# A change to a kernel

A Trainium2 kernel in raw Bass. Each change is traced through the code before it is run; then its result is given, and at the end why.

## The inputs

From the reference program:

~~~python
kernel_name = 'mk_prb_d1_jaxref_r4_eef77a'
_drawn_inputs = setup_inputs
def setup_inputs(seed: int=0):
    np.random.seed(seed)
    _w = jnp.asarray
    def _L0_attn_setup():
        import jax, jax.numpy as jnp
        import numpy as np
        B, T, D, H = (2, 512, 256, 16)
        DH = D // H
        ROPE_BASE = 10000.0
        def _rope(Xh, cos, sin):
            x0 = Xh[..., 0::2]
            x1 = Xh[..., 1::2]
            r0 = cos * x0 - sin * x1
            r1 = sin * x0 + cos * x1
            return jnp.stack((r0, r1), axis=-1).reshape(Xh.shape)
        key = jax.random.key(seed)
        ks = jax.random.split(key, 5)
        s = 1.0 / np.sqrt(D)
        return {'X': jax.random.normal(ks[0], (B, T, D), dtype=jnp.float32), 'W_q': jax.random.normal(ks[1], (D, D), dtype=jnp.float32) * s, 'W_k': jax.random.normal(ks[2], (D, D), dtype=jnp.float32) * s, 'W_v': jax.random.normal(ks[3], (D, D), dtype=jnp.float32) * s, 'W_o': jax.random.normal(ks[4], (D, D), dtype=jnp.float32) * s}
    _L0_attn_in = _L0_attn_setup()
    def _L0_ffn_setup():
        import jax, jax.numpy as jnp
        import numpy as np
        FP8_E4M3_MAX = 448.0
        def fake_quant_fp8(t):
            amax = jnp.max(jnp.abs(t))
            scale = FP8_E4M3_MAX / jnp.maximum(amax, 1e-12)
            q = (t * scale).astype(jnp.float8_e4m3fn).astype(jnp.float32)
            return q / scale
        key = jax.random.key(seed)
        k1, k2, k3 = jax.random.split(key, 3)
        d_in, d_out = (256, 256)
        x = jax.random.normal(k1, (4, 2048, d_in), dtype=jnp.float32)
        weight = jax.random.normal(k2, (d_out, d_in), dtype=jnp.float32) * (1.0 / np.sqrt(d_in))
        bias = jax.random.normal(k3, (d_out,), dtype=jnp.float32) * 0.01
        return {'x': x, 'weight': weight, 'bias': bias}
    _L0_ffn_in = _L0_ffn_setup()
    _d = {'L0_attn_X': _L0_attn_in['X'], 'L0_attn_W_q': _L0_attn_in['W_q'], 'L0_attn_W_k': _L0_attn_in['W_k'], 'L0_attn_W_v': _L0_attn_in['W_v'], 'L0_attn_W_o': _L0_attn_in['W_o'], 'L0_ffn_weight': _L0_ffn_in['weight'], 'L0_ffn_bias': _L0_ffn_in['bias']}
    _x0 = _d['L0_attn_X']
    _d['L0_attn_X'] = jax.random.normal(jax.random.fold_in(jax.random.key(seed), 1), (8, 512, 256), dtype=_x0.dtype)
    del _x0
    return _d
def setup_inputs(seed=0):
    import zlib
    import numpy as np
    out = dict(_drawn_inputs(seed))
    spreads = {}
    factors = {'L0_ffn_bias': 8.0}
    for name, (base, spread) in spreads.items():
        noise = np.random.default_rng([zlib.crc32(name.encode()), seed]).standard_normal(out[name].shape)
        drawn = base * np.exp(spread * noise) if base else spread * noise
        out[name] = jnp.asarray(drawn.astype(out[name].dtype))
    for name, factor in factors.items():
        out[name] = (out[name] * factor).astype(out[name].dtype)
    return out
~~~

## The kernel

This version passes the check below. Parts that the changes do not touch are left out, as marked.

~~~python
from contextlib import ExitStack
import numpy as np
import concourse.bass as bass
from concourse import mybir
F32 = mybir.dt.float32
BF16 = mybir.dt.bfloat16
F32R = mybir.dt.float32r
F16 = mybir.dt.float16
U32 = mybir.dt.uint32
ALU = mybir.AluOpType
ACT = mybir.ActivationFunctionType
AX = mybir.AxisListType
P = 128
NB, T, D = 8, 512, 256
H, DH = 16, 16
J = DH // 2
NQ = T // P
NC = D // P
HG = 4
NG = H // HG
SLOTS = 5 * NG
LEAD = 10
PAIR = 2 * T
SCALE = float(DH) ** -0.5
EPS = 1e-5
FP8_MAX = 448.0
NEG = -3.0e38
Q_PARTS = ((0,), (0, 1))
K_PARTS = ((0, 1), (0,))
HALF_STACK = 16 * (len(Q_PARTS) + len(K_PARTS))
ROWS = 3 * DH
HALF, HH = P // 2, H // 2
VW = DH + 1
SHIFT = 2
ONE_EXP, RANGE_EXP = 15, 4
MAX_BANKS = [[(0, 3, 0)], [(0, 0, 0), (0, 2, P)], [(1, 3, 0)], [(1, 0, 0), (1, 2, P)], [(0, 1, 0), (1, 1, 2 * P)]]
BANKS = H // 2 * len(MAX_BANKS)
ITEMS = H * NQ
ITEMS_UP_TO = [sum(len(MAX_BANKS[i % len(MAX_BANKS)]) for i in range(f + 1)) for f in range(BANKS)]
assert BANKS == 2 * SLOTS and ITEMS_UP_TO[-1] == ITEMS
OFFSETS = {("v", 0): -18, ("v", 1): -15, ("mt", 0): -4, ("mt", 1): 1, ("mt", 2): 6, ("mt", 3): 11,
# ... lines 42 to 44 left out
LAST_BUT_TWO = {("fin", 2): 42, ("fin", 3): 45}
LAST_BUT_ONE = {("at", 1): 30, ("fin", 0): 31, ("fin", 1): 32, ("fin", 2): 33, ("fin", 3): 34}
LAST_TURN, LAST_C0 = (12, 14, 19), 15
SPREAD = [(15, "spread", 0, 0), (17, "spread", 0, 1)]
EARLY = {("qk", 1, 0): -LEAD - 1, ("qk", 1, 1): -LEAD - 1, ("qk", 1, 2): -9, ("qk", 1, 3): -8, ("v", 0, 0): -2, ("v", 0, 1): -1, ("v", 1, 0): 0, ("v", 1, 1): 2}
CHAIN = {("rotate", 0): -27, ("high", 0): -24, ("low", 0): -23, ("write", 0): -21, ("rotate", 1): -21, ("high", 1): -19,
         ("low", 1): -18, ("write", 1): -16, ("read", 0, 0): -19, ("read", 0, 1): -15, ("read", 1, 0): -12,
         ("read", 1, 1): -7}
EARLY_CHAIN = {("rotate", 0): -10, ("high", 0): -9, ("low", 0): -8, ("write", 0): -7, ("rotate", 1): -7, ("high", 1): -6,
               ("low", 1): -5, ("write", 1): -2, ("read", 0, 0): -5, ("read", 0, 1): 0, ("read", 1, 0): 4,
               ("read", 1, 1): 5}
TURN_SLOT = {2: -10, 3: -8, 4: -7, 5: -6, 6: -4, 7: -3}
BUSY = {slot: 8 for slot in (4, 5, 7)}
FILL = {slot: 14 for slot in (-9, -6)}
LARGEST_SLOT = (0, 2, 4, 5, 7, 8, 9, 11)
DVE_STATS, ACT_STATS = (0, 1, 2, 3, 6, 7), (4, 5)
def schedule():
    order = {key: i for i, key in enumerate(OFFSETS)}
    items = [(EARLY.get((kind, n, k), SLOTS * n + (LAST_BUT_ONE.get((kind, k), off) if n == NB - 2 else LAST_BUT_TWO.get((kind, k), off) if n == NB - 3 else off)),
              order[kind, k], kind, n, k)
             for (kind, k), off in OFFSETS.items() for n in range(NB) if (kind, n) != ("qk", 0)]
    items += [(slot, len(order), kind, n, k) for slot, kind, n, k in SPREAD]
    items += [(slot, len(order), "busy", slot, count) for slot, count in BUSY.items()]
    return [(slot, kind, n, k) for slot, _, kind, n, k in sorted(items) if n < NB - 1 or kind not in ("o", "at", "fin")]
SHARED = schedule()
SHARED_BANK = {item[1:]: i % 2 for i, item in enumerate(SHARED)}
FIRST_SLOT, END_SLOT = -LEAD - 1, SLOTS * NB + 3
HALVES = 2 * SLOTS
ST_BANK = [i % 2 for i in range(HALVES)]
ST_BEFORE = [i - 2 for i in range(HALVES)]
def shared_at(slot, *kinds):
    return [item[1:] for item in SHARED if item[0] == slot and item[1] in kinds]
def exponent_slot(slot):
    n, s = divmod(slot, SLOTS)
    return (n, s) if 0 <= n < NB else None
def maximum_slot(slot):
    return exponent_slot(slot + LEAD)
def batch_at(slot, offset, first=0):
    n, rest = divmod(slot - offset, SLOTS)
    return n if rest == 0 and first <= n < NB else None
def chain_at(slot, *step):
    if slot == EARLY_CHAIN[step]:
        return 1
    return batch_at(slot, CHAIN[step], 2)
def residual_at(slot, loop, last, last_but_one=None):
    for n in range(NB):
        if slot == SLOTS * n + (last if n == NB - 1 else last_but_one or loop if n == NB - 2 else loop):
            return n
    return None
QUANT_STEPS = ("qv", "qe", "qc", "qw", "xq")
def quant_at(slot, step):
    k = QUANT_STEPS.index(step)
    first, last, loop = (25, 26, 27, 28, 30), (10, 11, 12, 13, 15), (11, 13, 14, 24, 26)
    return [n for n in range(NB) if SLOTS * n + (first if n == 0 else last if n == NB - 1 else loop)[k] == slot]
def wait_past(eng, sem, count):
    if not (isinstance(count, int) and count <= 0):
        eng.wait_ge(sem, count)
def unit_parts(u, half):
    if u < 2:
        return [(2 * u + half, 0, 0)]
    if u < 4:
        return [(2 * (u - 2) + half, 3, 0), (2 * (u - 2) + half, 1, P)]
    return [(2 * half + i, 2, 2 * P * i) for i in range(2)]
def attention_ffn_block(nc, x, wq, wk, wv, wo, wf, bias, cos, sin, out):
    with ExitStack() as ctx:
        def sb(name, shape, dt=F32):
            return ctx.enter_context(nc.sbuf_tensor(name, shape, dt))
        def pb(name, shape):
            return ctx.enter_context(nc.psum_tensor(name, shape, F32))
        def sem(name):
            return ctx.enter_context(nc.semaphore(name))
# ... lines 116 to 126 left out
        xnT = sb("xnT", [P, NB, NC, T])
# ... lines 128 to 149 left out
        rstd = sb("rstd", [P, NB, NQ])
        shift_x = sb("shift_x", [P, NB, NQ])
# ... lines 152 to 172 left out
        def xq_of(n):
            return xq[:, n % 2]
        def residual_of(n):
            return x_res[:, n % 2]
        def q_rows(n, h, rows, cols):
            lo = HALF * (h // HH)
            return q_st[lo:lo + rows, n % 2, h % HH, cols]
        def k_rows(n, h, rows, cols):
            lo = HALF * (h // HH)
            return k_st[lo:lo + rows, n % 2, h % HH, cols]
        def x_of(n):
            return xnT[:, n].rearrange("p c (u d) -> p (c u) d", d=D)
        wq_sb, wk_sb = [prob[2][:, i * NC * D:(i + 1) * NC * D].rearrange("p (c r m) -> p c r m", c=NC, r=2)
# ... lines 186 to 194 left out
        turn_ps = (st_ps[0], o_ps)
        w_max_ps = st_ps[1]
        qk_dram = nc.dram_tensor("qk_parts", [2, 2, 2, 2, J, H, T], F16, kind="Internal").ap()
# ... lines 198 to 202 left out
        parts_out = [sem(f"parts_out{w}") for w in range(2)]
# ... lines 204 to 208 left out
        consts = sem("consts")
        ln_stat = sem("ln_stat")
        ln_agg = sem("ln_agg")
        ln_ve = sem("ln_ve")
        ln_rstd = sem("ln_rstd")
        ln_sum = sem("ln_sum")
        ln_mean = sem("ln_mean")
        ln_square = sem("ln_square")
        ln_var = sem("ln_var")
        xn_done = sem("xn_done")
        xn_turned = sem("xn_turned")
        xnT_copied = sem("xnT_copied")
        amax_done = sem("amax_done")
        wquant = sem("wquant")
        wf_scaled = sem("wf_scaled")
        qw_exp = sem("qw_exp")
        w_high = sem("w_high")
        w_split = sem("w_split")
        wv_high = sem("wv_high")
        wv_split = sem("wv_split")
# ... lines 229 to 252 left out
        rotated = [sem(f"rotated{w}") for w in range(2)]
# ... lines 254 to 263 left out
        def halves(n):
            return [(0, 1), (1, 2)] if n == 0 else [(0, 2)]
        def rotate(eng, n, w):
            eng.wait_ge(roped, 4 * n + 2 * w + 2)
            wait_past(eng, low_done[w], 2 * n)
            eng.tensor_tensor(rot[:, w, 0], prod[:, w, 0], prod[:, w, 2], ALU.subtract).then_inc(rotated[w], 1)
            eng.tensor_tensor(rot[:, w, 1], prod[:, w, 1], prod[:, w, 3], ALU.add).then_inc(rotated[w], 1)
        def low(eng, n, w):
            for a, z in halves(n):
                eng.wait_ge(rotated[w], 2 * n + z)
                eng.wait_ge(hi_done[w], 2 * n + z)
                eng.tensor_tensor(parts[:, w, 1, a:z, :], rot[:, w, a:z], parts[:, w, 0, a:z, :],
                                  ALU.subtract).then_inc(low_done[w], z - a)
        block = ctx.enter_context(nc.Block())
        @block.sync
        def _(eng):
            def load_x(n):
                eng.dma_start(x_of(n), x[n].rearrange("(n p) d -> p n d", p=P)).then_inc(x_in[n], 16)
            def write_parts(n, w):
                eng.wait_ge(low_done[w], 2 * n + 2)
                eng.dma_start(qk_dram[n % 2, w].rearrange("t r j h n -> (j h) (t r) n"),
                              parts[:, w].rearrange("p t r n -> p (t r) n")).then_inc(parts_out[w], 16)
            def write_first(w):
                for t, (done, out_) in enumerate(((hi_done, early_out), (low_done, parts_out))):
                    eng.wait_ge(done[w], 2)
                    eng.dma_start(qk_dram[0, w].rearrange("t r j h n -> (j h) t r n")[:, t],
                                  parts[:, w, t]).then_inc(out_[w], 16)
            def read_stack(n, w, i, heads_of=None, done=None):
                eng.wait_ge(parts_out[w], 16 * (n + 1))
                if n == 0:
                    eng.wait_ge(early_out[w], 16)
                if n >= 2:
                    eng.wait_ge(st_full, HALVES * (n - 2) + HALVES // 2 * (i + 1))
                dst, runs = ((q_st, Q_PARTS), (k_st, K_PARTS))[w]
                src = qk_dram[n % 2, w].rearrange("t r j h n -> (t r j) h n")
                heads_of, done = heads_of or slice(H // 2 * i, H // 2 * (i + 1)), done or stack_in[i]
                row, at = HALF * i, slice(heads_of.start - HH * i, heads_of.stop - HH * i)
                for run_ in runs:
                    rows = DH * len(run_)
                    eng.dma_start(dst[row:row + rows, n % 2, at, :],
                                  src[DH * run_[0]:DH * run_[0] + rows, heads_of, :]).then_inc(done, 16)
                    row += rows
            def shift_rows(n, g):
                c = NG * n + g
                eng.wait_ge(shift_done, c + 1)
                row, at = HALF * (g * HG // HH) + ROWS, g * HG % HH
                for t in range(SHIFT):
                    eng.dma_start(q_st[row + t:row + t + 1, n % 2, at:at + HG, :],
                                  shift[:, t, :]).then_inc(shift_in[c % 2], 16)
            def load_residual(n):
                wait_past(eng, y_out, 16 * (n - 1))
                eng.dma_start(residual_of(n), x[n].rearrange("(n p) d -> p n d", p=P)).then_inc(res_in, 16)
            def store(n):
                to = out[n].rearrange("(n p) d -> p n d", p=P)
                if n < NB - 1:
                    eng.wait_ge(fin_done, 4 * n + 4)
                    eng.dma_start(to, residual_of(n)).then_inc(y_out, 16)
                else:
                    for qb in range(NQ):
                        eng.wait_ge(fin_done, 4 * n + 2 + qb + 1)
                        eng.dma_start(to[:, qb, :], residual_of(n)[:, qb, :]).then_inc(y_out, 16)
# ... lines 325 to 364 left out
        def _(eng):
            eng.memset(ident[:, :], 0.0).then_inc(consts, 1)
            eng.memset(half[:, :], -0.5).then_inc(consts, 1)
            eng.memset(causal[:, :], 0.0).then_inc(consts, 1)
            eng.memset(ones2[:, :], 1.0).then_inc(consts, 1)
            eng.wait_ge(consts, 4)
            eng.affine_select(out=ident[:, :], in_=ident[:, :], compare_op=ALU.not_equal, fill=1.0,
                              base=0, pattern=[[-1, P]], channel_multiplier=1).then_inc(consts, 1)
            eng.affine_select(out=causal[:, T - P:T], in_=causal[:, T - P:T], compare_op=ALU.is_ge, fill=NEG,
                              base=0, pattern=[[-1, P]], channel_multiplier=1).then_inc(consts, 1)
            def mean_of_sum(i):
                eng.wait_ge(ln_sum, NQ * (i + 1))
                eng.tensor_scalar(nmean[:, ACT_STATS[i], :], sums[:, i, :], -1.0 / D, None, ALU.mult).then_inc(ln_mean, 1)
            def invert(n):
                if n in ACT_STATS:
                    i = ACT_STATS.index(n)
                    eng.wait_ge(ln_square, NQ * (i + 1))
                    eng.tensor_scalar(ve[:, n, :], squares[:, i, :], 1.0 / D, EPS, ALU.mult, ALU.add).then_inc(ln_var, 1)
                    eng.wait_ge(ln_var, i + 1)
                else:
                    eng.wait_ge(ln_ve, 2 * (DVE_STATS.index(n) + 1))
                eng.tensor_tensor(rstd[:, n, :], ve[:, n, :], half[:, :], ALU.pow).then_inc(ln_rstd, 1)
                eng.wait_ge(ln_rstd, 2 * n + 1)
                eng.tensor_tensor(shift_x[:, n, :], nmean[:, n, :], rstd[:, n, :], ALU.mult).then_inc(ln_rstd, 1)
            def fill_ones(par):
                eng.memset(k_st[:, par, :, :].rearrange("p h t -> p (h t)").bitcast(F32),
                           float(np.array([2.0 ** ONE_EXP] * 2, np.float16).view(np.float32)[0])).then_inc(consts, 1)
            def split_weights(w):
                parts_of, raw = ((w_parts[0], wq_sb), (w_parts[1], wk_sb))[w]
                eng.wait_ge(w_high, w + 1)
                eng.tensor_tensor(parts_of[:, 1], raw, parts_of[:, 0].bitcast(F32), ALU.subtract).then_inc(w_split, 1)
            def split_x(n):
                eng.wait_ge(x_high, n)
                wait_past(eng, full["qk"], 4 * n if n > 1 else 0)
                wait_past(eng, full["v"], 2 * n if n > 1 else 0)
                eng.tensor_tensor(x_parts[:, 1], xnT[:, n], x_parts[:, 0].bitcast(F32), ALU.subtract)\
                   .then_inc(x_split, 1)
# ... lines 402 to 410 left out
                eng.wait_ge(exp_done, HALVES * n + 2 * (s + 1))
                eng.sem_inc(mask_begun)
                eng.affine_select(out=ap, in_=ap, compare_op=ALU.is_ge, fill=0.0, base=0,
                                  pattern=pat, channel_multiplier=-1).then_inc(masked, 1)
            nw = NC * D
            eng.wait_ge(consts, 6)
            fill_ones(0)
            eng.wait_ge(consts, 7)
            invert(0)
            eng.wait_ge(ln_rstd, 2)
            fill_ones(1)
            eng.wait_ge(consts, 8)
            invert(1)
            eng.wait_ge(ln_rstd, 4)
            split_weights(0)
            eng.wait_ge(w_split, 1)
            split_weights(1)
            eng.wait_ge(w_split, 2)
            eng.memset(v_sb[:, :, :, :, :], 1.0).then_inc(consts, 1)
            eng.wait_ge(consts, 9)
            for i in range(len(ACT_STATS)):
                mean_of_sum(i)
            eng.wait_ge(low_done[1], 2)
            split_x(1)
            invert(2)
            invert(3)
            for slot in range(FIRST_SLOT, END_SLOT):
                at = exponent_slot(slot)
                n = batch_at(slot, -32, 2)
                if n is not None:
                    split_x(n)
                if at is not None:
                    mask(*at)
                if slot == -1:
# ... lines 445 to 458 left out
                if slot == 22:
                    eng.wait_ge(wquant, 8)
                    eng.tensor_tensor(qv[:, 0:nw], qv[:, 0:nw], qe[:, 0:nw], ALU.add).then_inc(wquant, 1)
                    eng.wait_ge(wquant, 9)
                    eng.tensor_tensor(wf_q[:, :, :].rearrange("p c n -> p (c n)"), qv[:, 0:nw], qe[:, 0:nw],
                                      ALU.subtract).then_inc(wquant, 1)
                for n in quant_at(slot, "qw"):
                    eng.wait_ge(qc_done, n + 1)
                    eng.tensor_tensor(qv[:, :], qv[:, :], qe[:, :], ALU.add).then_inc(qw_done, 1)
                for n in quant_at(slot, "xq"):
                    eng.wait_ge(qw_done, n + 1)
# ... lines 470 to 479 left out
        def _(eng):
            def statistics(*batches):
                for n in batches:
                    eng.wait_ge(x_in[n], 16)
                    for t in range(NQ):
                        eng.bn_stats(stats[:, n, t, :], x_of(n)[:, t, :]).then_inc(ln_stat, 1)
                for n in batches:
                    eng.wait_ge(ln_stat, NQ * (DVE_STATS.index(n) + 1))
                    eng.sem_inc(agg_begun)
                    for t in range(NQ):
                        eng.bn_aggr(mv_b[:, n, t, :], stats[:, n, t, :]).then_inc(ln_agg, 1)
                for n in batches:
                    eng.wait_ge(ln_agg, NQ * (DVE_STATS.index(n) + 1))
                    eng.tensor_scalar(ve[:, n, :], mv_b[:, n, :, 1], EPS, None, ALU.add).then_inc(ln_ve, 1)
                    eng.tensor_scalar(nmean[:, n, :], mv_b[:, n, :, 0], -1.0, None, ALU.mult).then_inc(ln_ve, 1)
            def largest(n):
                eng.wait_ge(xnT_copied, 2 * (n + 1))
                eng.tensor_reduce(amax[:, n:n + 1], x_of(n), AX.XY, ALU.max,
                                  apply_absolute_value=True).then_inc(amax_done, 1)
            def rope(n, k, bank):
                r, w = k % 2, k // 2
                eng.wait_ge(full["qk"], 4 * n + k + 1)
                if r == 0:
                    wait_past(eng, rotated[w], 2 * n)
                a, c = (prod[:, w, 0], prod[:, w, 1]) if r == 0 else (prod[:, w, 3], prod[:, w, 2])
                to_range = qk_scale[:, w:w + 1]
                eng.scalar_tensor_tensor(out=a, in0=bank[:, :], scalar=to_range, in1=cos_sb[:, :], op0=ALU.mult, op1=ALU.mult)
                eng.scalar_tensor_tensor(out=c, in0=bank[:, :], scalar=to_range, in1=sin_sb[:, :], op0=ALU.mult, op1=ALU.mult)\
                   .then_inc(roped, 1)
# ... lines 509 to 553 left out
            def norm(n, qb, bank):
                o = bank[:, :].rearrange("p (h w) -> p h w", h=H)
                eng.wait_ge(full["o"], 4 * n + qb + 1)
                wait_past(eng, normed, 4 * n + qb)
                eng.reciprocal(rden[:, :, None], o[:, :, DH:DH + 1]).then_inc(recip_done, 1)
                eng.wait_ge(recip_done, 4 * n + qb + 1)
                if qb == 0:
                    wait_past(eng, full["at"], 2 * n)
                eng.tensor_tensor(attn[:, qb, :].rearrange("p (h w) -> p h w", h=H), o[:, :, 0:DH],
                                  rden[:, :, None].to_broadcast([P, H, DH]), ALU.mult).then_inc(normed, 1)
            def finish(n, qb, bank):
                eng.wait_ge(full["fin"], 4 * n + qb + 1)
                if qb == 0:
                    eng.wait_ge(res_done, n + 1)
                eng.scalar_tensor_tensor(out=residual_of(n)[:, qb, :], in0=bank[:, 0:D], scalar=both[:, 0:1],
                                         in1=residual_of(n)[:, qb, :], op0=ALU.mult, op1=ALU.add)\
                   .then_inc(fin_done, 1)
            def norm_last(g):
# ... lines 572 to 575 left out
                wait_past(eng, normed, 4 * n + g)
                eng.reciprocal(d[:, :, :, None], o[:, :, :, DH:DH + 1]).then_inc(recip_done, 1)
                eng.wait_ge(recip_done, 4 * n + g + 1)
                if g == 0:
                    eng.wait_ge(full["at"], 2 * n)
                eng.tensor_tensor(attn[:, :, g * HG * DH:(g + 1) * HG * DH].rearrange("p q (h w) -> p q h w", h=HG),
                                  o[:, :, :, 0:DH], d[:, :, :, None].to_broadcast([P, NQ, HG, DH]),
                                  ALU.mult).then_inc(normed, 1)
            def finish_first_half(i):
                n = NB - 1
                eng.wait_ge(full["fin"], 4 * n + i + 1)
                eng.wait_ge(res_done, n + 1)
                two = residual_of(n)[:, 2 * i:2 * i + 2, :].rearrange("p q d -> p (q d)")
                eng.scalar_tensor_tensor(out=two, in0=tail_out[i][:, :], scalar=both[:, 0:1], in1=two,
                                         op0=ALU.mult, op1=ALU.add).then_inc(fin_done, 1)
            def finish_last(qb):
                n = NB - 1
                eng.wait_ge(full["fin"], 4 * n + 2 + qb + 1)
                if qb == 0:
                    eng.wait_ge(fin_done, 4 * n + 2)
                eng.scalar_tensor_tensor(out=residual_of(n)[:, qb, :], in0=tail_out[qb][:, 0:D], scalar=both[:, 0:1],
                                         in1=residual_of(n)[:, qb, :], op0=ALU.mult, op1=ALU.add)\
                   .then_inc(fin_done, 1)
            def split_max(n, g, bank):
                c = NG * n + g
                rows = ITEMS // NG
                eng.wait_ge(full["mt"], c + 1)
                if c > 0:
                    eng.wait_ge(shift_in[(c - 1) % 2], 32 * ((c - 1) // 2 + 1))
                eng.tensor_scalar(shift[:, 0, :], bank[0:rows, 0:P], -2.0 ** -ONE_EXP, None, ALU.mult).then_inc(shift_hi, 1)
                eng.wait_ge(shift_hi, c + 1)
                eng.scalar_tensor_tensor(out=shift[:, 1, :], in0=bank[0:rows, 0:P], scalar=-2.0 ** -ONE_EXP,
                                         in1=shift[:, 0, :], op0=ALU.mult, op1=ALU.subtract)\
                   .then_inc(shift_done, 1)
            def weights_largest():
                eng.wait_ge(w_qk_in, 16 * 2)
                eng.tensor_reduce(w_max[:, :], prob[2][:, :].rearrange("p (w e) -> p w e", w=2), AX.X, ALU.max,
                                  apply_absolute_value=True).then_inc(w_max_done, 1)
                eng.wait_ge(consts, 6)
                eng.wait_ge(w_max_full, 1)
                eng.tensor_reduce(w_max_r[:, :], w_max_ps[0:2, 0:P], AX.X, ALU.max).then_inc(w_max_done, 1)
                eng.wait_ge(w_max_done, 2)
                eng.tensor_scalar(w_max_d[:, :], ident[0:2, 0:2], w_max_r[:, 0:1], None, ALU.mult).then_inc(w_max_done, 1)
            def weights_range():
                eng.wait_ge(w_max_full, 2)
                eng.tensor_scalar(w_exp[:, :].bitcast(U32), w_max_ps[:, 0:2].bitcast(U32), 0x7F800000, None,
                                  ALU.bitwise_and).then_inc(w_max_done, 1)
                eng.wait_ge(w_max_done, 4)
                eng.tensor_scalar(w_exp[:, :], w_exp[:, :], 2.0 ** -60, None, ALU.max).then_inc(w_max_done, 1)
                eng.wait_ge(w_max_done, 5)
                eng.reciprocal(w_inv[:, :], w_exp[:, :]).then_inc(w_max_done, 1)
                eng.tensor_scalar(exp_scale[:, :], w_exp[:, 0:1], w_exp[:, 1:2], SCALE * 4.0 ** -RANGE_EXP, ALU.mult,
                                  ALU.mult).then_inc(w_max_done, 1)
                eng.wait_ge(w_max_done, 6)
                eng.tensor_scalar(qk_scale[:, :], w_inv[:, :], 2.0 ** RANGE_EXP, None, ALU.mult).then_inc(w_max_done, 1)
                eng.wait_ge(w_max_done, 8)
            statistics(0)
            weights_largest()
            statistics(1)
            weights_range()
            eng.wait_ge(cos_in, 16 * 2)
            rope(0, 0, first_ps[0])
            rope(0, 1, first_ps[1])
            rotate(eng, 0, 0)
            rope(0, 2, first_ps[2])
            low(eng, 0, 0)
            rope(0, 3, first_ps[3])
            rotate(eng, 0, 1)
            low(eng, 0, 1)
            statistics(2, 3)
            for slot in range(FIRST_SLOT, END_SLOT):
                at = maximum_slot(slot)
                if at is not None:
                    n, s = at
                    row_max(n, 2 * s)
                    row_max(n, 2 * s + 1)
                if slot in LARGEST_SLOT:
                    largest(LARGEST_SLOT.index(slot))
# ... lines 654 to 674 left out
        def _(eng):
            def normalise(n):
                eng.wait_ge(ln_rstd, 2 * n + 2)
                for t in range(NQ):
                    eng.activation(x_of(n)[:, t, :], x_of(n)[:, t, :], ACT.Identity, bias=shift_x[:, n, t:t + 1],
                                   scale=rstd[:, n, t:t + 1]).then_inc(xn_done, 1)
            def add_up(i):
                eng.wait_ge(x_in[ACT_STATS[i]], 16)
                wait_past(eng, ln_sum, NQ * i)
                for t in range(NQ):
                    eng.activation(unread[:, t, :], x_of(ACT_STATS[i])[:, t, :], ACT.Identity, accum_out=sums[:, i, t:t + 1])\
                       .then_inc(ln_sum, 1)
            def add_squares(i):
                eng.wait_ge(ln_mean, i + 1)
                eng.wait_ge(ln_sum, NQ * len(ACT_STATS))
                wait_past(eng, ln_square, NQ * i)
                for t in range(NQ):
                    eng.activation(unread[:, t, :], x_of(ACT_STATS[i])[:, t, :], ACT.Square,
                                   bias=nmean[:, ACT_STATS[i], t:t + 1], accum_out=squares[:, i, t:t + 1])\
                       .then_inc(ln_square, 1)
            def copy_turned(n):
                eng.wait_ge(xn_turned, 2 * n + 2)
                for c in range(NC):
                    eng.copy(xnT[:, n, c, :], turn_ps[c][:, :]).then_inc(xnT_copied, 1)
            def high(n, w):
                wait_past(eng, parts_out[w], 16 * n)
                for a, z in halves(n):
                    eng.wait_ge(rotated[w], 2 * n + z)
                    eng.copy(parts[:, w, 0, a:z, :], rot[:, w, a:z]).then_inc(hi_done[w], z - a)
            def high_x(n):
                eng.wait_ge(xnT_copied, 2 * n + 2)
                wait_past(eng, full["qk"], 4 * n if n > 1 else 0)
                wait_past(eng, full["v"], 2 * n if n > 1 else 0)
                eng.copy(x_parts[:, 0], xnT[:, n]).then_inc(x_high, 1)
            def exp(n, s):
                g, u = divmod(s, 5)
                if n > 0 or g > 0:
                    eng.wait_ge(pv_done, 8 * n + 2 * (g - 1) + (1, 1, 2, 2, 2)[u])
                for half in range(2):
                    eng.wait_ge(st_full, 2 * (SLOTS * n + s) + half + 1)
                    eng.activation(prob[u][:, half * T:(half + 1) * T], st_ps[ST_BANK[2 * s + half]][:, :],
                                   ACT.Exp, scale=exp_scale[:, 0:1]).then_inc(exp_done, 1)
            def copy_v(n, i, bank):
                eng.wait_ge(full["v"], 2 * n + i + 1)
                if i == 0:
                    wait_past(eng, pv_done, 8 * (n - 1))
                eng.copy(v_sb[:, n % 2, 2 * i:2 * i + 2, :, 0:DH],
                         bank[:, :].rearrange("p (k h w) -> p k h w", k=2, h=H)).then_inc(v_copied, 1)
            def copy_heads(n, g):
                eng.wait_ge(pv_done, 8 * n + 2 * (g + 1))
                if g == 0:
                    wait_past(eng, full["o"], 4 * n)
                eng.copy(heads[:, g, :], o_ps[:, :]).then_inc(heads_copied, 1)
            def copy_at(n, i, bank):
                eng.wait_ge(full["at"], 2 * n + i + 1)
                wait_past(eng, full["fin"], 4 * (n - 1) + 2 * i + 2)
                eng.copy(attnT[:, 2 * i:2 * i + 2], bank[:, :].rearrange("p (q c n) -> p q c n", q=2, c=NC))\
                   .then_inc(at_copied, 1)
            def copy_last_at(c):
                n = NB - 1
                eng.wait_ge(full["at"], 2 * n + c + 1)
                eng.wait_ge(full["fin"], 4 * n)
                for a, z in ((0, NQ),) if c == 0 else ((0, 2), (2, NQ)):
                    eng.copy(attnT[:, a:z, c, :], tail_at[:, a * P:z * P].rearrange("p (q n) -> p q n", n=P))\
                       .then_inc(at_copied, 1)
            nw = NC * D
            normalise(0)
            eng.wait_ge(w_qk_in, 16 * 2)
            for parts_of, raw in zip(w_parts, (wq_sb, wk_sb)):
                eng.copy(parts_of[:, 0], raw).then_inc(w_high, 1)
            copy_turned(0)
            normalise(1)
            add_up(0)
            high(0, 0)
            copy_turned(1)
            add_up(1)
# ... lines 751 to 756 left out
            for slot in range(FIRST_SLOT, END_SLOT):
# ... lines 758 to 760 left out
                if slot == -1:
                    eng.wait_ge(w_split, 2)
                    eng.wait_ge(consts, 9)
                    eng.wait_ge(w_max_done, 8)
                n = batch_at(slot, -34, 2)
# ... lines 766 to 808 left out
                        high(n, w)
            copy_last_at(1)
        @block.tensor
        def _(eng):
            eng.wait_ge(consts, 6)
            def keep_busy(count, bank=s_ps[2]):
                for _ in range(count):
                    eng.matmul(bank[:, 0:P], ident[:, :], ident[:, :], start=True, stop=True)
            def turn_rows(n):
                eng.wait_ge(xn_done, NQ * (n + 1))
                for c in range(NC):
                    wait_past(eng, xnT_copied, 2 * (n - 1) + c + 1)
                    for t in range(NQ):
                        mm = eng.transpose(turn_ps[c][:, t * P:(t + 1) * P], x_of(n)[:, t, c * P:(c + 1) * P],
                                           ident[:, :])
                    mm.then_inc(xn_turned, 1)
            def project_whole(k):
                if k == 0:
                    eng.wait_ge(w_qk_in, 16 * 2)
                    eng.wait_ge(xnT_copied, 2)
                w = (wq_sb, wk_sb)[k // 2]
                for c in range(NC):
                    mm = eng.matmul(first_ps[k][:, :], w[:, c, k % 2, :], xnT[:, 0, c, :],
                                    start=(c == 0), stop=(c == NC - 1))
                mm.then_inc(full["qk"], 1)
            def project(n, k, bank):
                eng.wait_ge(x_split, n)
                eng.wait_ge(w_split, 2)
                terms = [(wp, xp, c) for wp, xp in ((0, 0), (0, 1), (1, 0)) for c in range(NC)]
                for i, (wp, xp, c) in enumerate(terms):
                    mm = eng.matmul(bank[:, :], w_parts[k // 2][:, wp, c, k % 2, :], x_parts[:, xp, c, :],
                                    start=(i == 0), stop=(i == len(terms) - 1))
                return mm
            def attend(n, s, half, at):
                g, u = divmod(s, 5)
                i, units = 2 * s + half, unit_parts(u, half)
                if at == 0:
# ... lines 846 to 856 left out
            def compare(n, f, at):
                pair, m = divmod(f, len(MAX_BANKS))
                if at == 0:
                    if n == 0 and f in (0, BANKS // NG):
                        eng.wait_ge(first_in[f // (BANKS // NG)], HALF_STACK)
                    elif f % (BANKS // 2) == 0:
                        i = f // (BANKS // 2)
                        eng.wait_ge(stack_in[i], HALF_STACK * (n + i))
                    wait_past(eng, max_done, ITEMS * n + (ITEMS_UP_TO[f - 3] if f >= 3 else ITEMS_UP_TO[f - 3] - ITEMS))
                i, qb, col = MAX_BANKS[m][at]
                h = 2 * pair + i
# ... lines 868 to 872 left out
            def scores(at, ahead):
                for half in range(2):
                    for i in range(2):
                        if at is not None and i < len(unit_parts(at[1] % 5, half)):
                            attend(*at, half, i)
                        if ahead is not None and i < len(MAX_BANKS[(2 * ahead[1] + half) % len(MAX_BANKS)]):
                            compare(ahead[0], 2 * ahead[1] + half, i)
            def project_v(n, i, bank):
                eng.wait_ge(xnT_copied, 2 * n + 2)
                if n == 0:
                    eng.wait_ge(w_in, 16 * 4)
                for t in range(2):
                    for c in range(NC):
                        mm = eng.matmul(bank[:, t * D:(t + 1) * D], xnT[:, n, c, (2 * i + t) * P:(2 * i + t + 1) * P],
                                        wv_sb[:, c, :], start=(c == 0), stop=(c == NC - 1))
                return mm
            def project_v_parts(n, i, bank):
                if n == 0:
                    return project_v(n, i, bank)
                eng.wait_ge(x_split, n)
                eng.wait_ge(wv_split, 1)
                terms = [(wp, xp, c) for wp, xp in ((0, 0), (0, 1), (1, 0)) for c in range(NC)]
                for t in range(2):
                    for j, (wp, xp, c) in enumerate(terms):
                        mm = eng.matmul(bank[:, t * D:(t + 1) * D], x_parts[:, xp, c, (2 * i + t) * P:(2 * i + t + 1) * P],
                                        wv_parts[:, wp, c, :], start=(j == 0), stop=(j == len(terms) - 1))
                return mm
            def turn_heads(n, qb, bank):
                eng.wait_ge(heads_copied, 4 * n + 4)
                for g in range(NG):
                    mm = eng.transpose(bank[:, g * P:(g + 1) * P], heads[:, g, qb * P:(qb + 1) * P],
                                       ident[:, :])
                return mm
            def turn_attn(n, qb, bank, at):
                eng.wait_ge(normed, 4 * n + qb + 1)
                for c in range(NC):
                    mm = eng.transpose(bank[:, at + c * P:at + (c + 1) * P], attn[:, qb, c * P:(c + 1) * P],
                                       ident[:, :])
                return mm
            def turn_two(n, i, bank):
                turn_attn(n, 2 * i, bank, 0)
                return turn_attn(n, 2 * i + 1, bank, D)
            def output_of_attn(n, qb, bank, first):
                eng.wait_ge(at_copied, 2 * n + qb // 2 + 1)
                if (n, qb) == (0, 0):
                    eng.wait_ge(wo_scaled, 2)
                for c in range(NC):
                    mm = eng.matmul(bank[:, 0:D], attnT[:, qb, c, :], wo_sb[:, c, :],
                                    start=(first and c == 0), stop=(not first and c == NC - 1))
                return mm
            def output_of_input(n, qb, bank, first):
                if qb == 0:
                    eng.wait_ge(xq_done, n + 1)
                for c in range(NC):
                    mm = eng.matmul(bank[:, 0:D], xq_of(n)[:, c, qb * P:(qb + 1) * P], wf_q[:, c, :],
                                    start=(first and c == 0), stop=(not first and c == NC - 1))
                return mm
            def outputs(n, qb, bank):
                output_of_attn(n, qb, bank, True)
                return output_of_input(n, qb, bank, False)
            def turn_heads_last(g):
                n = NB - 1
                eng.wait_ge(heads_copied, 4 * n + g + 1)
                eng.wait_ge(max_done, ITEMS * NB)
                if g >= 2:
                    eng.wait_ge(fin_done, 4 * n)
                for qb in range(NQ):
                    mm = eng.transpose(tail_o[g][:, qb * P:(qb + 1) * P], heads[:, g, qb * P:(qb + 1) * P], ident[:, :])
                mm.then_inc(full["o"], 1)
            def turn_attn_last(c):
                n = NB - 1
                eng.wait_ge(normed, 4 * n + 2 * (c + 1))
                if c == 1:
                    eng.wait_ge(at_copied, 2 * n + 1)
                for qb in range(NQ):
                    mm = eng.transpose(tail_at[:, qb * P:(qb + 1) * P], attn[:, qb, c * P:(c + 1) * P], ident[:, :])
                mm.then_inc(full["at"], 1)
            def outputs_first_half(i):
                n = NB - 1
                eng.wait_ge(at_copied, 2 * n + 1)
                eng.wait_ge(xq_done, n + 1)
                eng.wait_ge(normed, 4 * n + i + 1)
                for qb in (2 * i, 2 * i + 1):
                    at = tail_out[i][:, (qb % 2) * D:(qb % 2 + 1) * D]
                    for c in range(NC):
                        eng.matmul(at, xq_of(n)[:, c, qb * P:(qb + 1) * P], wf_q[:, c, :], start=(c == 0), stop=False)
                    mm = eng.matmul(at, attnT[:, qb, 0, :], wo_sb[:, 0, :], start=False, stop=True)
                mm.then_inc(full["fin"], 1)
            def outputs_last(qb):
                n = NB - 1
                eng.wait_ge(at_copied, 2 * n + 1 + qb // 2 + 1)
                eng.wait_ge(fin_done, 4 * n + 2)
                eng.matmul(tail_out[qb][:, 0:D], attnT[:, qb, 1, :], wo_sb[:, 1, :], start=True, stop=True)\
                   .then_inc(full["fin"], 1)
            def turn_max(n, g, bank):
                per = ITEMS // NG
                eng.wait_ge(max_done, ITEMS * n + per * (g + 1))
                return eng.transpose(bank[0:per, 0:P], rowmax[:, per * g:per * (g + 1)], ident[:, :])
            def spread_maxima(n, step, bank):
                if step == 0:
                    eng.wait_ge(amax_done, NB + 3)
                    return eng.transpose(bank[0:2, 0:P], amax2[:, :], ident[:, :])
                eng.wait_ge(wquant, 2)
                return eng.matmul(bank[:, 0:2], ones2[:, :], amax_d[:, :], start=True, stop=True)
# ... lines 977 to 993 left out
            def first_block(n, g):
                pv(n, g, 2, ((0, (0, 1)),)).then_inc(pv_done, 1)
            def other_blocks(n, g):
                pv(n, g, 5, ((1, (2, 3)), (3, (2, 3)), (2, (4,)))).then_inc(pv_done, 1)
            def bank_free(item):
                kind, n, k = item
                at = [i[1:] for i in SHARED].index(item)
                if at >= 2:
                    kind, n, k = SHARED[at - 2][1:]
                    if kind == "spread":
                        eng.wait_ge(wquant, 1 + 4 * k)
                    elif kind != "busy":
                        done, per = reader[kind]
                        eng.wait_ge(done, per * n + k + 1)
                else:
                    eng.wait_ge(roped, at + 1)
            do = {"qk": project, "v": project_v_parts, "o": turn_heads, "at": turn_two, "fin": outputs,
                  "mt": turn_max, "spread": spread_maxima}
            keep_busy(22)
            eng.wait_ge(w_max_done, 1)
            eng.transpose(w_max_ps[0:2, 0:P], w_max[:, :], ident[:, :]).then_inc(w_max_full, 1)
            turn_rows(0)
            eng.wait_ge(w_max_done, 3)
            eng.matmul(w_max_ps[:, 0:2], ones2[:, :], w_max_d[:, :], start=True, stop=True).then_inc(w_max_full, 1)
            keep_busy(4)
            for k in range(4):
                project_whole(k)
            turn_rows(1)
# ... lines 1022 to 1025 left out
            for slot in range(FIRST_SLOT, END_SLOT):
                if slot == 0:
                    eng.wait_ge(xnT_copied, 2 * NB)
                    eng.wait_ge(consts, 9)
                if slot in FILL:
                    keep_busy(FILL[slot], st_ps[1])
# ... lines 1032 to 1069 left out
def kernel(L0_attn_X, L0_attn_W_q, L0_attn_W_k, L0_attn_W_v, L0_attn_W_o, L0_ffn_weight, L0_ffn_bias):
    import concourse.bacc as bacc
    from concourse.bass_utils import run_bass_kernel_spmd
    def turned(w):
        return np.ascontiguousarray(np.asarray(w).T)
    def pairs(w):
        return np.ascontiguousarray(np.asarray(w).reshape(H, J, 2, D).transpose(3, 2, 1, 0).reshape(D, 2, J * H))
# ... lines 1077 to 1084 left out
    args = [nc.dram_tensor(f"{k}_dram", a.shape, F32, kind="ExternalInput").ap() for k, a in arrays.items()]
    args.append(nc.dram_tensor("out_dram", (NB, T, D), F32, kind="ExternalOutput").ap())
# ... lines 1087 to 1090 left out
~~~

## The check

Each version is built for the chip and then run in the instruction-level simulator with its race detector on. The run must end, and the outputs must be finite and agree with the reference within bounds. A version can fail by a data race, a semaphore race, a deadlock, NaN or inf, wrong values, a read of memory that it has not written, or a refusal by the build. The simulator fills memory that was never written with NaN and refuses most reads of bytes that still belong to an earlier tile.

## Change 1, to the kernel above

~~~diff
--- before.py
+++ after.py
@@ -216,6 +216,7 @@
         ln_square = sem("ln_square")
         ln_var = sem("ln_var")
         xn_done = sem("xn_done")
+        xn_first = sem("xn_first")
         xn_turned = sem("xn_turned")
         xnT_copied = sem("xnT_copied")
         amax_done = sem("amax_done")
@@ -289,20 +290,22 @@
                     eng.dma_start(qk_dram[0, w].rearrange("t r j h n -> (j h) t r n")[:, t],
                                   parts[:, w, t]).then_inc(out_[w], 16)
             def read_stack(n, w, i, heads_of=None, done=None):
-                eng.wait_ge(parts_out[w], 16 * (n + 1))
                 if n == 0:
                     eng.wait_ge(early_out[w], 16)
+                else:
+                    eng.wait_ge(parts_out[w], 16 * (n + 1))
                 if n >= 2:
                     eng.wait_ge(st_full, HALVES * (n - 2) + HALVES // 2 * (i + 1))
                 dst, runs = ((q_st, Q_PARTS), (k_st, K_PARTS))[w]
                 src = qk_dram[n % 2, w].rearrange("t r j h n -> (t r j) h n")
                 heads_of, done = heads_of or slice(H // 2 * i, H // 2 * (i + 1)), done or stack_in[i]
                 row, at = HALF * i, slice(heads_of.start - HH * i, heads_of.stop - HH * i)
-                for run_ in runs:
+                for run_, row in sorted(zip(runs, (row, row + DH * len(runs[0]))), key=lambda r: len(r[0])):
                     rows = DH * len(run_)
+                    if n == 0 and len(run_) == 2:
+                        eng.wait_ge(parts_out[w], 16)
                     eng.dma_start(dst[row:row + rows, n % 2, at, :],
                                   src[DH * run_[0]:DH * run_[0] + rows, heads_of, :]).then_inc(done, 16)
-                    row += rows
             def shift_rows(n, g):
                 c = NG * n + g
                 eng.wait_ge(shift_done, c + 1)
@@ -417,21 +420,21 @@
             fill_ones(0)
             eng.wait_ge(consts, 7)
             invert(0)
-            eng.wait_ge(ln_rstd, 2)
-            fill_ones(1)
-            eng.wait_ge(consts, 8)
             invert(1)
             eng.wait_ge(ln_rstd, 4)
             split_weights(0)
             eng.wait_ge(w_split, 1)
-            split_weights(1)
-            eng.wait_ge(w_split, 2)
+            rotate(eng, 0, 0)
+            eng.wait_ge(rotated[0], 2)
+            fill_ones(1)
+            eng.wait_ge(consts, 8)
             eng.memset(v_sb[:, :, :, :, :], 1.0).then_inc(consts, 1)
             eng.wait_ge(consts, 9)
             for i in range(len(ACT_STATS)):
                 mean_of_sum(i)
             eng.wait_ge(low_done[1], 2)
             split_x(1)
+            split_weights(1)
             invert(2)
             invert(3)
             for slot in range(FIRST_SLOT, END_SLOT):
@@ -607,10 +610,19 @@
                 eng.scalar_tensor_tensor(out=shift[:, 1, :], in0=bank[0:rows, 0:P], scalar=-2.0 ** -ONE_EXP,
                                          in1=shift[:, 0, :], op0=ALU.mult, op1=ALU.subtract)\
                    .then_inc(shift_done, 1)
-            def weights_largest():
+            def normalise_first():
+                eng.wait_ge(ln_rstd, 2)
+                for t in range(NQ):
+                    eng.tensor_scalar(x_of(0)[:, t, :], x_of(0)[:, t, :], rstd[:, 0, t:t + 1], shift_x[:, 0, t:t + 1],
+                                      ALU.mult, ALU.add).then_inc(xn_first, 1)
+            def copy_first():
+                eng.wait_ge(xn_turned, 2)
+                eng.tensor_copy(xnT[:, 0, 1, :], turn_ps[1][:, :]).then_inc(xnT_copied, 1)
+            def weights_lines():
                 eng.wait_ge(w_qk_in, 16 * 2)
                 eng.tensor_reduce(w_max[:, :], prob[2][:, :].rearrange("p (w e) -> p w e", w=2), AX.X, ALU.max,
                                   apply_absolute_value=True).then_inc(w_max_done, 1)
+            def weights_largest():
                 eng.wait_ge(consts, 6)
                 eng.wait_ge(w_max_full, 1)
                 eng.tensor_reduce(w_max_r[:, :], w_max_ps[0:2, 0:P], AX.X, ALU.max).then_inc(w_max_done, 1)
@@ -630,17 +642,19 @@
                 eng.tensor_scalar(qk_scale[:, :], w_inv[:, :], 2.0 ** RANGE_EXP, None, ALU.mult).then_inc(w_max_done, 1)
                 eng.wait_ge(w_max_done, 8)
             statistics(0)
+            weights_lines()
+            normalise_first()
             weights_largest()
+            copy_first()
             statistics(1)
             weights_range()
             eng.wait_ge(cos_in, 16 * 2)
             rope(0, 0, first_ps[0])
             rope(0, 1, first_ps[1])
-            rotate(eng, 0, 0)
             rope(0, 2, first_ps[2])
-            low(eng, 0, 0)
             rope(0, 3, first_ps[3])
             rotate(eng, 0, 1)
+            low(eng, 0, 0)
             low(eng, 0, 1)
             statistics(2, 3)
             for slot in range(FIRST_SLOT, END_SLOT):
@@ -694,7 +708,7 @@
                        .then_inc(ln_square, 1)
             def copy_turned(n):
                 eng.wait_ge(xn_turned, 2 * n + 2)
-                for c in range(NC):
+                for c in range(NC if n > 0 else 1):
                     eng.copy(xnT[:, n, c, :], turn_ps[c][:, :]).then_inc(xnT_copied, 1)
             def high(n, w):
                 wait_past(eng, parts_out[w], 16 * n)
@@ -738,7 +752,6 @@
                     eng.copy(attnT[:, a:z, c, :], tail_at[:, a * P:z * P].rearrange("p (q n) -> p q n", n=P))\
                        .then_inc(at_copied, 1)
             nw = NC * D
-            normalise(0)
             eng.wait_ge(w_qk_in, 16 * 2)
             for parts_of, raw in zip(w_parts, (wq_sb, wk_sb)):
                 eng.copy(parts_of[:, 0], raw).then_inc(w_high, 1)
@@ -815,9 +828,12 @@
                 for _ in range(count):
                     eng.matmul(bank[:, 0:P], ident[:, :], ident[:, :], start=True, stop=True)
             def turn_rows(n):
-                eng.wait_ge(xn_done, NQ * (n + 1))
+                if n == 0:
+                    eng.wait_ge(xn_first, NQ)
+                else:
+                    eng.wait_ge(xn_done, NQ * n)
                 for c in range(NC):
-                    wait_past(eng, xnT_copied, 2 * (n - 1) + c + 1)
+                    wait_past(eng, xnT_copied, 2 if n == 1 else 2 * (n - 1) + c + 1)
                     for t in range(NQ):
                         mm = eng.transpose(turn_ps[c][:, t * P:(t + 1) * P], x_of(n)[:, t, c * P:(c + 1) * P],
                                            ident[:, :])
@@ -833,7 +849,7 @@
                 mm.then_inc(full["qk"], 1)
             def project(n, k, bank):
                 eng.wait_ge(x_split, n)
-                eng.wait_ge(w_split, 2)
+                eng.wait_ge(w_split, k // 2 + 1 if n == 1 else 2)
                 terms = [(wp, xp, c) for wp, xp in ((0, 0), (0, 1), (1, 0)) for c in range(NC)]
                 for i, (wp, xp, c) in enumerate(terms):
                     mm = eng.matmul(bank[:, :], w_parts[k // 2][:, wp, c, k % 2, :], x_parts[:, xp, c, :],
@@ -1009,7 +1025,7 @@
                     eng.wait_ge(roped, at + 1)
             do = {"qk": project, "v": project_v_parts, "o": turn_heads, "at": turn_two, "fin": outputs,
                   "mt": turn_max, "spread": spread_maxima}
-            keep_busy(22)
+            keep_busy(17)
             eng.wait_ge(w_max_done, 1)
             eng.transpose(w_max_ps[0:2, 0:P], w_max[:, :], ident[:, :]).then_inc(w_max_full, 1)
             turn_rows(0)
~~~

### Trace

1. Hunks in order.
 - New semaphore `xn_first`.
 - `read_stack` (sync): for n = 0 the `parts_out[w]` wait moves to the two-part run, the short run goes first, and rows come from a zip.
 - Pool: `ln_rstd` wait 2 removed. `rotate(eng, 0, 0)` added (prod, rot, `rotated[0]`). `fill_ones(1)` goes after it and `split_weights(1)` after `split_x(1)`.
 - DVE: `normalise_first`, `copy_first` and `weights_lines` split out. `rotate(0, 0)` leaves DVE and `low(0, 0)` moves after `rotate(0, 1)`.
 - ACT: `copy_turned(0)` copies c = 0 only, and `normalise(0)` is gone.
 - PE: `turn_rows` waits, the `w_split` threshold in `project`, and `keep_busy(17)`.

2. `read_stack` rows. For q, runs are `((0,), (0, 1))`, zipped with (row, row+16): (0,) at row, (0,1) at row+16. For k, `((0, 1), (0,))` is zipped with (row, row+32): (0,1) at row, (0,) at row+32. These equal the old running sums. `sorted` consumes `row` before the loop rebinds it. Each call still makes two increments of 16, so `HALF_STACK` = 64 still counts four DMAs.

3. Does the early short run read bytes not yet written? Source rows are `(t r j)`, so 0..15 are t = 0, the high part. `write_first` sends t = 0 with `early_out` and t = 1 with `parts_out`. The short run waits `early_out[w]` ≥ 16, and the long run also waits `parts_out[w]` ≥ 16. The t = 1 write that may be in flight lies in the other t block of `qk_dram[0, w]`, so the bytes are disjoint. The full count of 16 means landed, as the Trainium skill states for DMA semaphores. For n ≥ 1 the wait is 16(n+1), as before.

4. Could ACT's `high(1, w)` overwrite `parts` while the early write still reads it? It waits `parts_out` ≥ 16, not `early_out`. The chain is: sync waits `early_out` before any n = 0 read, PE's `compare` at slot -10 waits `first_in` = 64 ahead of `turn_rows(2)`, and ACT's `copy_turned(2)`, also at slot -10, waits for the `xn_turned` of that turn. Batch 1's `rope` is placed in unprinted lines, but `CHAIN`'s early rotate is at -10 and high at -9. The diff leaves this relation as it was: both waits still precede completion of the four reads.

5. Batch 0 normalisation. Pool's `invert(0)` raises `ln_rstd` to 2; DVE waits 2, then runs four in-place `tensor_scalar` with two fp32 `[P,1]` scalars. Two pointer scalars need one dtype, and `rstd` and `shift_x` are both default F32. The operands coincide exactly, so the partial-overlap hazard does not arise. Earlier readers of `x_of(0)` are the `bn_stats`, and `bn_aggr` waited on `ln_stat`. PE waits `xn_first` ≥ 4.

6. With the Pool wait on `ln_rstd` 2 gone, can DVE's wait be met by `invert(1)`'s first increment? `invert(1)` needs `ln_ve` ≥ 4, which DVE's `statistics(1)` supplies only after `copy_first`, hence after that wait. The wait cannot be met wrongly. `invert(1)` itself waits 3, then reaches 4.

7. `xnT_copied` now has two producers. ACT gives one for c = 0 and DVE one for c = 1, both after `xn_turned` ≥ 2. Can a wait of 2 be met by two ACT increments? ACT's next are in `copy_turned(1)`, after `xn_turned` ≥ 4, from `turn_rows(1)`. That waits `2 if n == 1`, and `project_whole(0)` waits 2 before it. So 2 means both. For n = 2 the waits are 3 and 4, all ACT in order; for n = 7, 13 and 14. A wait of 1 is no longer made.

8. Banks: DVE reads `turn_ps[1]` (`o_ps`) and ACT reads `st_ps[0]`; PE meanwhile may write `w_max_ps` (`st_ps[1]`). `project_whole` comes after both copies. PE has read all of `x_of(0)` before either copy overwrites half of xnT, since both wait 2. No bank is shared.

9. `xn_done` loses batch 0's four. `turn_rows(1)` waits 4, met by `normalise(1)`; n = 2 waits 8, n = 7 waits 28. The count closes, provided batches are normalised in order as before.

10. Start-up cycle? PE: `w_max_done` 1, transpose, `turn_rows(0)`, then `w_max_done` 3. DVE: `weights_lines` (1), `normalise_first`, `weights_largest` (needs `w_max_full` 1, PE's earlier transpose), then `copy_first`, which needs `turn_rows(0)`. ACT's `w_high` copies need only `w_qk_in`. All can advance. `ident` is guarded by PE's `consts` 6.

11. `rotate(0, 0)` on Pool. It waits `roped` ≥ 2, after DVE's ropes 0 and 1; both `prod` writes of one rope are on DVE, a strict FIFO, and the later one carries the increment. The operands are named among SBUF tensors and the instructions are subtract and add. ACT's `high(0, 0)` waits `rotated[0]` at 1 and 2, and DVE's `low(0, 0)` waits both those and `hi_done`. `prod` reuse: `rope(1, 0)` waits `rotated[0]` ≥ 2. `rot` reuse: the next rotate waits `low_done[0]` ≥ 2, so its increments to `rotated[0]` come strictly later.

12. Cycle through that move? Pool order: `invert(1)`, `split_weights(0)`, rotate, `fill_ones(1)`, v_sb memset, means, `low_done[1]`. ACT runs `add_up(0)`, `high(0, 0)`, `copy_turned(1)`, `add_up(1)`. The second mean needs `add_up(1)`, which needs rotate, which precedes it on Pool. DVE's `low(0, 0)` needs only `high(0, 0)`, and `rotate(0, 1)` precedes it. `high(0, 1)` is not in the printed prelude, so its position is unverified.

13. `fill_ones(1)` later: is k_st parity 1 still filled before batch 1's DMA? Pool waits `consts` 8 and 9 before `split_x(1)`, which gates `project(1)` through `x_split`, then rope, low, `parts_out` ≥ 32 and the DMA. Increment numbers 8 and 9 keep their order, and ACT's `consts` 9 wait still covers `v_sb`. Aliases in omitted declarations cannot be checked.

14. `split_weights(1)` later: `project(1, 0..1)` reads `w_parts[0]` and waits `w_split` 1; k = 2, 3 wait 2. Its source `wk_sb` sits in `prob[2]`; ACT waits `w_split` 2 at slot -1, before the first exp at slot 0. Does this close a cycle? Pool reaches it after `x_high` 1 and `low_done[1]`. PE needs `x_split` 1 already at slot -11, so the x_high producer must come ahead of PE's slots. Neither dependency needs PE slot -9 or ACT slot -1 in the printed lines.

15. `copy_turned(0)` no longer follows an ACT normalise, but `xn_turned` carries the order from DVE through PE. Fewer `keep_busy` matmuls remove only throwaway writes to `s_ps[2]`.

16. No printed line gives a fault. The riskiest new access is the split write of `xnT[:, 0]` by ACT and DVE under one semaphore, closed by `wait_past(eng, xnT_copied, 2 if n == 1 else ...)`. The early high-part read is closed by `early_out`, and the two-part run after it also by the second wait, on `parts_out`. The remaining doubt is the unprinted prelude and buffer aliases. The forecast is a pass.

Verdict before the run: it passes the check (chance of passing: 86 in 100).

### Result

The version passed the check. It also gave the right result on a Trainium2 chip.

## Why change 1 passed

A near version failed with a data race:

~~~text
RaceCondition: Single-core race (core 0)
WRITE(xnT) without proper synchronization with prior op READ(xnT) which is PE instruction #23, but this WRITE is only synchronized with PE instructions through #22.
Prior Instruction I-4160 :  PE Matmult out=[dt.float32@o_ps_set:[[512, 128], [1, 128]]] in=[dt.float32@ident_set:[[128, 128], [1, 128]], dt.float32@xnT_set+128:[[8192, 128], [1, 128]]] start_tensor_calc=True stop_tensor_calc=True is_transpose=True tile_size=(128, 128) tile_position=(0, 0) 
Current Instruction I-2996 : ACT TensorCopy wait:S[xn_turned]>=1 out=[dt.float32@xnT_set:[[8192, 128], [1, 512]]] in=[dt.float32@st_ps0_set:[[512, 128], [1, 512]]]  update:S[xnT_copied]++1
~~~

From that version to this one:

~~~diff
--- before.py
+++ after.py
@@ -708,8 +708,5 @@
                        .then_inc(ln_square, 1)
             def copy_turned(n):
-                if n == 0:
-                    eng.wait_ge(xn_turned, 1)
-                else:
-                    eng.wait_ge(xn_turned, 2 * n + 2)
+                eng.wait_ge(xn_turned, 2 * n + 2)
                 for c in range(NC if n > 0 else 1):
                     eng.copy(xnT[:, n, c, :], turn_ps[c][:, :]).then_inc(xnT_copied, 1)
~~~

The place most easily broken is the in-place turn of batch 0. `x_of(0)` is a rearranged view of `xnT[:, 0]`, and `turn_rows(0)` reads all four row tiles twice: four transposes of columns 0 to 127, one `xn_turned` increment, then four of columns 128 to 255 and a second. ACT's copy of `xnT[:, 0, 0, :]` overwrites 512 elements per partition, which are row tiles 0 and 1 at all 256 columns. Full PSUM data for c = 0 therefore does not free the source. `eng.wait_ge(xn_turned, 2 * n + 2)` makes ACT wait 2, and `copy_first` waits 2 as well.

The near version let ACT go at 1. Its message names the pair: the write of `xnT_set` with `wait:S[xn_turned]>=1` against a PE transpose reading `xnT_set+128` into `o_ps_set`, the first c = 1 transpose. The counts fit: 17 `keep_busy` matmuls, one `w_max` transpose and four c = 0 transposes make 22, so that read is #23. The banks differ; the clash is in SBUF.

The rule comes from the code's aliasing and the message; the Trainium skill adds that engines run in parallel and order only through semaphores. The near version on a chip: not run.

The trace in hindsight. The forecast was right. Step 8 decided it: both copies wait 2, so PE has read all of `x_of(0)` first. Step 4 is false in "`CHAIN`'s early rotate is at -10": `CHAIN` has `("rotate", 0): -27` and `("high", 0): -24`; -10 and -9 stand in `EARLY_CHAIN`. Step 16 credits the split write to `turn_rows`' `xnT_copied` wait; that guards PE's later reuse of the banks, while `xn_turned` guards the write itself. Steps 4, 8, 12, 13 and 14 lean on left-out lines: batch 1's chain, the mapping of `st_ps` and `o_ps`, the ACT prelude, buffer aliases, the `x_high` producer. The passing run settles those doubts for the checker, and the chip run gave a right result.

To carry over. When a transposed result is copied back over its own source, work out which bytes each copy overwrites and make it wait for the last read of those bytes, rather than only for the half of the result it copies.
